# A change to a kernel

A Trainium2 kernel in Tile for eight cores. Each change is traced through the code before it is run; then its result is given, and at the end why.

## The inputs

From the reference program:

~~~python
kernel_name = 'mk_macaron_d1_jaxref_r4_16e6c2'
_drawn_inputs = setup_float32
def setup_float32(seed: int=0):
    np.random.seed(seed)
    _w = jnp.asarray
    def _L0_attn_setup():
        import jax, jax.numpy as jnp
        import numpy as np
        B, T, C = (4, 1024, 256)
        H = 16
        LS = 64
        EPS = 1e-06
        def rmsnorm(x, w):
            xf = x.astype(jnp.float32)
            y = xf * jax.lax.rsqrt(jnp.mean(xf * xf, axis=-1, keepdims=True) + EPS)
            return y.astype(x.dtype) * w
        key = jax.random.key(0)
        k1, k2, k3 = jax.random.split(key, 3)
        x = jax.random.normal(k1, (B, T, C), dtype=jnp.float32)
        w_qkv = jax.random.normal(k2, (C, 3 * C), dtype=jnp.float32) * (1.0 / np.sqrt(C))
        ln_w = jnp.ones((C,), dtype=jnp.float32)
        w_proj = jax.random.normal(k3, (C, C), dtype=jnp.float32) * (1.0 / np.sqrt(C))
        return {'x': x, 'w_qkv': w_qkv, 'ln_w': ln_w, 'w_proj': w_proj}
    _L0_attn_in = _L0_attn_setup()
    def _L0_ffn_setup():
        import jax, jax.numpy as jnp
        import numpy as np
        B, S, H = (4, 512, 256)
        E, K = (8, 2)
        I_R, I_S = (4 * H, 8 * H)
        CAP_FACTOR = 1.25
        SCALE = 1.0
        key = jax.random.key(0)
        ks = jax.random.split(key, 9)
        std = 0.02
        return {'x': jax.random.normal(ks[0], (B, S, H), jnp.float32), 'router_w': std * jax.random.normal(ks[1], (E, H), jnp.float32), 'rg': std * jax.random.normal(ks[2], (E, H, I_R), jnp.float32), 'ru': std * jax.random.normal(ks[3], (E, H, I_R), jnp.float32), 'rd': std * jax.random.normal(ks[4], (E, I_R, H), jnp.float32), 'sg': std * jax.random.normal(ks[5], (H, I_S), jnp.float32), 'su': std * jax.random.normal(ks[6], (H, I_S), jnp.float32), 'sd': std * jax.random.normal(ks[7], (I_S, H), jnp.float32)}
    _L0_ffn_in = _L0_ffn_setup()
    _d = {'L0_attn_x': _L0_attn_in['x'], 'L0_attn_w_qkv': _L0_attn_in['w_qkv'], 'L0_attn_ln_w': _L0_attn_in['ln_w'], 'L0_attn_w_proj': _L0_attn_in['w_proj'], 'L0_ffn_router_w': _L0_ffn_in['router_w'], 'L0_ffn_rg': _L0_ffn_in['rg'], 'L0_ffn_ru': _L0_ffn_in['ru'], 'L0_ffn_rd': _L0_ffn_in['rd'], 'L0_ffn_sg': _L0_ffn_in['sg'], 'L0_ffn_su': _L0_ffn_in['su'], 'L0_ffn_sd': _L0_ffn_in['sd']}
    _x0 = _d['L0_attn_x']
    _d['L0_attn_x'] = jax.random.normal(jax.random.fold_in(jax.random.key(0), 1), (2, 2048, 256), dtype=_x0.dtype)
    del _x0
    return _d
def setup_float32(seed=0):
    import zlib
    import numpy as np
    out = dict(_drawn_inputs(seed))
    spreads = {'L0_attn_ln_w': (1.0, 0.2)}
    factors = {'L0_ffn_router_w': 3.758, 'L0_ffn_rg': 3.293, 'L0_ffn_ru': 3.254, 'L0_ffn_rd': 3.248}
    for name, (base, spread) in spreads.items():
        noise = np.random.default_rng([zlib.crc32(name.encode()), seed]).standard_normal(out[name].shape)
        drawn = base * np.exp(spread * noise) if base else spread * noise
        out[name] = jnp.asarray(drawn.astype(out[name].dtype))
    for name, factor in factors.items():
        out[name] = (out[name] * factor).astype(out[name].dtype)
    return out
def setup_inputs():
    return {k: jnp.asarray(v).astype(jnp.bfloat16) for k, v in setup_float32(0).items()}
~~~

## The kernel

This version passes the check below. Parts that the changes do not touch are left out, as marked.

~~~python
from contextlib import nullcontext
import numpy as np
import ml_dtypes
import concourse.bass as bass
from concourse import mybir
from concourse.replica_groups import get_cc_xor_peer_info
F32 = mybir.dt.float32
BF = mybir.dt.bfloat16
FH = mybir.dt.float16
I32 = mybir.dt.int32
U32 = mybir.dt.uint32
ALU = mybir.AluOpType
ACTF = mybir.ActivationFunctionType
AX = mybir.AxisListType.X
GROUPS = [list(range(8))]
CORE = ("core_a", "core_b", "hbm")
EPS_LN = 1e-5
EPS_ATT = 1e-6
EPS_MOE = float(np.finfo(np.float32).eps)
NEG = -1e30
def input_shard_spec():
    return {
        "L0_attn_x": ("core_a", ("core_b", "hbm"), None),
        "L0_ffn_rg": (CORE, None, None),
        "L0_ffn_ru": (CORE, None, None),
        "L0_ffn_rd": (CORE, None, None),
    }
def _constants():
# ... lines 29 to 37 left out
    before = np.zeros((128, 15, 4, 8), np.float32)
# ... lines 39 to 47 left out
    causal = np.tile(causal1, (1, 8))
# ... lines 49 to 57 left out
    ca = np.concatenate([causal, basel.reshape(128, 1024), np.tile(caust, (1, 4))], axis=1).astype(
# ... lines 59 to 67 left out
    ebase = np.tile(640.0 * e8, 4)
# ... lines 69 to 78 left out
    ).astype(np.float32)
    return [np.ascontiguousarray(a) for a in (cb, ca, ch, cf)]
def kernel(tc, ins, outs):
    nc = tc.nc
# ... lines 83 to 95 left out
    ):
        pid = nc.vector.partition_id()
        xb = pp.tile([128, 4, 256], BF, name="xb")
        xv = x_in[0].rearrange("(t p) c -> p t c", p=128)
        nc.sync.dma_start(out=xb[:, 0:2], in_=xv[:, 0:2])
        nc.sync.dma_start(out=xb[:, 2:4], in_=xv[:, 2:4])
        cb = cp.tile([128, cb_np.shape[1]], BF, name="cb")
        nc.scalar.dma_start(out=cb[:], in_=cb_d[:, :])
        cf = cp.tile([128, cf_np.shape[1]], F32, name="cf")
        nc.scalar.dma_start(out=cf[:], in_=cf_d[:, :])
        ch = cp.tile([128, ch_np.shape[1]], FH, name="ch")
# ... lines 107 to 122 left out
        rw = cp.tile([8, 256], BF, name="rw")
        nc.sync.dma_start(out=rw[:], in_=ins["L0_ffn_router_w"][:, :])
        lnw = cp.tile([128, 2], BF, name="lnw")
        nc.scalar.dma_start(out=lnw[:], in_=ins["L0_attn_ln_w"].rearrange("(k p) -> p k", p=128))
        w_sg = wp.tile([128, 2, 2048], BF, name="w_sg")
        w_su = wp.tile([128, 2, 2048], BF, name="w_su")
        w_sd = wp.tile([128, 16, 256], BF, name="w_sd")
        w_rg = wp.tile([128, 2, 1024], BF, name="w_rg")
        w_ru = wp.tile([128, 2, 1024], BF, name="w_ru")
        w_rd = wp.tile([128, 8, 256], BF, name="w_rd")
        w_qkv = wp.tile([128, 2, 768], BF, name="w_qkv")
        w_pr = wp.tile([128, 2, 256], BF, name="w_pr")
        ca = cp.tile([128, ca_np.shape[1]], BF, name="ca")
# ... lines 136 to 140 left out
        for c in range(4):
            s = slice(c * 512, (c + 1) * 512)
            nc.sync.dma_start(out=w_sg[:, :, s], in_=sg_v[:, :, s])
            nc.sync.dma_start(out=w_su[:, :, s], in_=su_v[:, :, s])
        def hold(w, src):
            nc.gpsimd.tensor_copy(w[(slice(0, 1), 0, slice(0, 1))], src)
        def load_routed(src):
            for w, n in ((w_rg, "rg"), (w_ru, "ru"), (w_rd, "rd")):
                hold(w, src)
                nc.sync.dma_start(out=w[:], in_=ins["L0_ffn_" + n][0].rearrange("(k p) i -> p k i", p=128))
        def load_rest(src):
            hold(w_sd, src)
            nc.sync.dma_start(out=w_sd[:], in_=ins["L0_ffn_sd"].rearrange("(k p) i -> p k i", p=128))
            hold(w_qkv, src)
            nc.sync.dma_start(out=w_qkv[:], in_=ins["L0_attn_w_qkv"].rearrange("(k p) i -> p k i", p=128))
            hold(w_pr, src)
            nc.sync.dma_start(out=w_pr[:], in_=ins["L0_attn_w_proj"].rearrange("(k p) i -> p k i", p=128))
            nc.gpsimd.tensor_copy(ca[0:1, 0:1], src)
            nc.sync.dma_start(out=ca[:], in_=ca_d[:, :])
        scr = cp.tile([128, 1], F32, name="scr")
        zeros = cp.tile([128, 512], BF, name="zeros")
        nc.vector.memset(zeros[:], 0.0)
        def warm(n):
            wps = ps.tile([128, 512], F32, name="wps", tag="gu", bufs=6)
            for _ in range(n):
                nc.tensor.matmul(wps[:], zeros[:, 0:128], zeros[:], start=True, stop=True)
        nc.scalar.activation(scr[:], zeros[:, 0:1], ACTF.Silu)
        rwT = cp.tile([128, 2, 8], BF, name="rwT")
        rsum = cp.tile([128, 8], F32, name="rsum")
        osel = cp.tile([32, 4], BF, name="osel")
        before = cp.tile([32, 8, 32], BF, name="before")
        def router_setup():
            tp = ps.tile([128, 2, 8], BF, name="tp", tag="tp")
            for k in range(2):
                nc.tensor.transpose(tp[:, k, :], rw[:, k * 128 : (k + 1) * 128], ident[0:8, 0:8])
            nc.vector.tensor_copy(rwT[:], tp[:])
            rsp = ps.tile([128, 8], F32, name="rsp", tag="tp")
            for k in range(2):
                nc.tensor.matmul(rsp[:], ones, rwT[:, k, :], start=k == 0, stop=k == 1)
            nc.vector.tensor_copy(rsum[:], rsp[:])
        def core_setup():
            nc.vector.tensor_copy(osel[:], oselc[:, bass.ds(pid * 4, 4)])
            nc.vector.tensor_copy(
                before[:].rearrange("p c x -> p (c x)"), beforec[:, bass.ds((7 - pid) * 32, 256)]
            )
        iotaw = cp.tile([128, 128, 8], FH, name="iotaw")
        hmask = cp.tile([128, 2, 8, 64], FH, name="hmask")
        lnq = cp.tile([128, 2], F32, name="lnq")
        vbd = pp.tile([128, 4, 2, 8, 2, 17], FH, name="vbd")
        every = pp.tile([128, 4, 8, 256], BF, name="every")
        def late_setup():
            nc.vector.tensor_copy(iotaw[:], iota0.unsqueeze(2).broadcast_to((128, 128, 8)))
            with tc.issue_after(pows[-1].ins):
                nc.gpsimd.memset(vbd[:], 0.0)
                nc.gpsimd.memset(vbd[0:64, :, :, :, 0, 16:17], 1.0)
                nc.gpsimd.memset(vbd[64:128, :, :, :, 1, 16:17], 1.0)
            nc.vector.tensor_tensor(lnq[:], lnw[:], lnw[:], ALU.mult)
            nc.vector.tensor_scalar(lnq[:], lnq[:], 0.25, None, ALU.mult)
            for k in range(2):
                nc.vector.tensor_scalar(
                    hmask[:, k].rearrange("p h c -> p (h c)"), hmaskc, lnq[:, k : k + 1], None, ALU.mult
                )
# ... lines 203 to 207 left out
        def powm(out_ap, in_ap, n):
            with tc.high_priority():
                pows.append(nc.gpsimd.tensor_tensor(out_ap, in_ap, mhalf[:, 0:n], ALU.pow))
        def ln_stats(xt, mv, tiles):
            for t in tiles:
                st = wk.tile([128, 6], F32, name="st", tag="st", bufs=4)
                nc.vector.bn_stats(st[:], xt[:, t, :])
                nc.vector.bn_aggr(mv[:, t, :], st[:])
        def ln_rstd(mv, rstd, t0, n):
            ve = wk.tile([128, n], F32, name="ve", tag="ve%d" % n, bufs=4)
            nc.vector.tensor_scalar(ve[:], mv[:, t0 : t0 + n, 1], EPS_LN, None, ALU.add)
            powm(rstd[:, t0 : t0 + n], ve[:], n)
        def ln_apply(xt, xln, mv, rstd, t, eng):
            return eng.tensor_scalar(
                xln, xt[:, t, :], mv[:, t, 0:1], rstd[:, t : t + 1], ALU.subtract, ALU.mult
            )
        def transposed(xln, xlnT, t):
            tp = ps.tile([128, 2, 128], FH, name="tp", tag="tp")
            for k in range(2):
                nc.tensor.transpose(tp[:, k, :], xln[:, t, k * 128 : (k + 1) * 128], identh)
            nc.scalar.copy(xlnT[:, :, t * 128 : (t + 1) * 128], tp[:])
        def glu(w_g, w_u, k_it, rhsT, n, hT):
            for it in range(k_it):
                s = slice(it * 128, (it + 1) * 128)
                gu = ps.tile([128, 2, 256], F32, name="gu", tag="gu", bufs=6)
                for w, o in ((w_g, gu[:, 0, :n]), (w_u, gu[:, 1, :n])):
                    for k in range(2):
                        nc.tensor.matmul(o, w[:, k, s], rhsT[:, k, :n], start=k == 0, stop=k == 1)
                a = wk.tile([128, 512], F32, name="a", tag="silu", bufs=4)
                nc.scalar.activation(a[:, :n], gu[:, 0, :n], ACTF.Silu)
                last = nc.vector.tensor_tensor(hT[:, it, :n], gu[:, 1, :n], a[:, :n], ALU.mult)
            return last
        def ffn(layer, xt, xln, xlnT, mv, rstd, xraw=None, front=None, down_first=0):
            L = str(layer)
            rows = nc.dram_tensor("rows" + L, (128, 8, 1024), FH)
            eo = nc.dram_tensor("eo" + L, (8, 128, 1280), BF)
            b48 = (128, 4, 8)
            b248 = (128, 2, 4, 8)
            lg = wk.tile([128, 4, 8], F32, name="lg")
            mx = pp.tile([128, 4, 8], F32, name="mx", tag="mx")
            is01 = pp.tile([128, 2, 4, 8], F32, name="is01", tag="is01")
            selT = pp.tile([32, 128], BF, name="selT", tag="selT")
            selA = pp.tile([32, 8, 128], BF, name="selA", tag="selA")
            hS = pp.tile([128, 16, 512], BF, name="hS", tag="hS")
            xg = wk.tile([128, 5, 256], FH, name="xg")
            idx = wk.tile([128, 2, 4], I32, name="idx")
            wv = wk.tile([128, 2, 4], F32, name="wv")
            d = {}
            def router_logits():
                lp = ps.tile([128, 4, 8], F32, name="lp", tag="tp")
                for t in range(4):
                    ts = slice(t * 128, (t + 1) * 128)
                    for k in range(2):
                        src = xlnT if xraw is None else xraw
                        nc.tensor.matmul(lp[:, t, :], src[:, k, ts], rwT[:, k, :], start=k == 0, stop=k == 1)
                d["lp"] = lp
            def router_offset():
                mw = wk.tile([128, 4, 8], F32, name="mw")
                nc.vector.tensor_tensor(
                    mw[:], mv[:, :, 0:1].broadcast_to(b48), rsum[:].unsqueeze(1).broadcast_to(b48), ALU.mult
                )
                d["mw"] = mw
            def router_top2():
                if xraw is None:
                    nc.vector.tensor_copy(lg[:], d["lp"][:])
                else:
                    nc.vector.tensor_tensor(lg[:], d["lp"][:], d["mw"][:], ALU.subtract)
                mi = wk.tile([128, 4, 8], U32, name="mi")
                for t in range(4):
                    nc.vector.max(mx[:, t, :], lg[:, t, :])
                for t in range(4):
                    nc.vector.max_index(mi[:, t, :], mx[:, t, :], lg[:, t, :])
                nc.vector.tensor_tensor(
                    is01[:],
                    iota8.unsqueeze(1).unsqueeze(2).broadcast_to(b248),
                    mi[:, :, 0:2].rearrange("p t s -> p s t").unsqueeze(3).broadcast_to(b248),
                    ALU.is_equal,
                )
                sel = wk.tile([128, 4, 8], BF, name="sel")
                d["sel"] = sel
                nc.vector.tensor_tensor(sel[:], is01[:, 0], is01[:, 1], ALU.add)
            def selection_transposed():
                sel = d["sel"]
                sT = ps.tile([32, 128], F32, name="sT", tag="tp")
                nc.tensor.matmul(sT[:], sel[:].rearrange("p t e -> p (t e)"), ident, start=True, stop=True)
                nc.vector.tensor_copy(selT[:], sT[:])
            def send():
                with tc.collective(
                    replica_groups=GROUPS, shared_outs=[selA[:], rows[:, :, :]], sems=2, stream="sel"
                ) as cc:
                    inc = cc.remote_dma_broadcast_einops(
                        selA[:], selT[:], remote_sem=cc.sems[0], repeat="R p f -> S p R f"
                    )
                    inc2 = cc.remote_dma_broadcast_einops(
                        rows[:, :, :],
                        xln[:].rearrange("p t c -> p (t c)"),
                        remote_sem=cc.sems[1],
                        repeat="R p f -> S p R f",
                    )
                    cc.wait_inc(cc.sems[0], inc, acquire=[selA[:]])
                    cc.wait_inc(cc.sems[1], inc2, acquire=[rows[:, :, :]])
                if layer == 0:
                    load_routed(selA[0:1, 7, 0:1])
            def own_column():
                op = ps.tile([128, 8, 4], F32, name="op", tag="tp")
                for c in range(8):
                    nc.tensor.matmul(op[:, c, :], selA[:, c, :], osel[:], start=True, stop=True)
                own = wk.tile([128, 32], BF, name="own")
                nc.vector.tensor_copy(own[:], op[:].rearrange("p c t -> p (c t)"))
                d["own"] = own
            def own_places():
                own = d["own"]
                pp2 = ps.tile([128, 2, 32], F32, name="pp2", tag="tp")
                nc.tensor.matmul(pp2[:, 0, :], ones, own[:], start=True, stop=True)
                nc.tensor.matmul(pp2[:, 1, :], tri2, own[:], start=True, stop=True)
                scn = wk.tile([128, 32], F32, name="scn")
                nc.vector.tensor_tensor_scan(scn[:], scanm, pp2[:, 0, :], 0.0, ALU.mult, ALU.add)
                val = wk.tile([128, 32], I32, name="val")
                nc.vector.scalar_tensor_tensor(val[:], scn[:], 4095.0, pp2[:, 1, :], ALU.add, ALU.add)
                lo_i = wk.tile([128, 32], I32, name="lo_i")
                nc.vector.tensor_scalar(lo_i[:], val[:], 127, None, ALU.bitwise_and)
                hi = wk.tile([128, 32], I32, name="hi")
                nc.vector.tensor_scalar(hi[:], val[:], 7, None, ALU.arith_shift_right)
                lo = wk.tile([128, 32], FH, name="lo")
                nc.vector.tensor_copy(lo[:], lo_i[:])
                hoh = wk.tile([128, 5, 32], FH, name="hoh")
# ... lines 334 to 340 left out
                rh = wk.tile([128, 5, 32], FH, name="rh")
                nc.vector.tensor_tensor(rh[:], hoh[:], rowid.unsqueeze(1).broadcast_to(b532), ALU.mult)
                d["lo"], d["rh"] = lo, rh
                d["lp2"] = ps.tile([128, 5], F32, name="lp2", tag="tp")
            def one_hot(jb):
                oh = wk.tile([128, 128, 8], FH, name="oh", tag="oh", bufs=4)
                nc.vector.tensor_tensor(
                    oh[:],
                    iotaw[:],
                    d["lo"][:, jb * 8 : jb * 8 + 8].unsqueeze(1).broadcast_to((128, 128, 8)),
                    ALU.is_equal,
                )
                d["oh", jb] = oh
            def place(jb):
                for j in range(8 * jb, 8 * jb + 8):
                    nc.tensor.matmul(
                        d["lp2"][:], d["oh", jb][:, :, j % 8], d["rh"][:, :, j], start=j == 0, stop=j == 31
                    )
            def fetch():
                lst = wk.tile([128, 5], I32, name="lst")
                nc.vector.tensor_scalar(lst[:], d["lp2"][:], 2048.0, None, ALU.add)
                rows_v = rows[:, :, :].rearrange("p c (t f) -> (p c t) f", t=4)
                for i in range(5):
                    nc.gpsimd.indirect_dma_start(
                        out=xg[:, i, :],
                        out_offset=None,
                        in_=rows_v,
                        in_offset=bass.IndirectOffsetOnAxis(ap=lst[:, i : i + 1], axis=0),
                    )
                if layer == 0:
                    load_rest(xg[0:1, 4, 0:1])
            ua = {}
            def pe(it, c0=0, n=512):
                s = slice(it * 128, (it + 1) * 128)
                if n == 256:
                    gu = ps.tile([128, 2, 256], F32, name="gu", tag="gu", bufs=6)
                    g, u = gu[:, 0, :], gu[:, 1, :]
                else:
                    g = ps.tile([128, 512], F32, name="g", tag="gu", bufs=6)[:]
                    u = ps.tile([128, 512], F32, name="u", tag="gu", bufs=6)[:]
                for w, o in ((w_sg, g), (w_su, u)):
                    for k in range(2):
                        nc.tensor.matmul(o, w[:, k, s], xlnT[:, k, c0 : c0 + n], start=k == 0, stop=k == 1)
                a = wk.tile([128, 512], F32, name="a", tag="silu", bufs=4)
                nc.scalar.activation(a[:, :n], g, ACTF.Silu)
                ua[it, c0] = (u, a)
            def mul(it, c0=0, n=512):
                u, a = ua.pop((it, c0))
                nc.vector.scalar_tensor_tensor(hS[:, it, c0 : c0 + n], u, 0.5, a[:, :n], ALU.mult, ALU.mult)
            def token_scale():
                ms = wk.tile([128, 4], F32, name="ms")
                nc.vector.tensor_tensor(ms[:], rstd[:], rstd[:], ALU.mult)
                nc.vector.tensor_tensor(ms[:], ms[:], mv[:, :, 1], ALU.mult)
                nc.vector.tensor_scalar(ms[:], ms[:], EPS_MOE, None, ALU.add)
                r2 = wk.tile([128, 4], F32, name="r2")
                powm(r2[:], ms[:], 4)
                d["r2"] = r2
            def combine_weights():
                r2 = d["r2"]
                if xraw is not None:
                    nc.vector.tensor_tensor(r2[:], r2[:], rstd[:], ALU.mult)
                dd = wk.tile([128, 4], F32, name="dd")
                nc.vector.tensor_tensor(dd[:], mx[:, :, 0], mx[:, :, 1], ALU.subtract)
                nc.vector.tensor_tensor(dd[:], dd[:], r2[:], ALU.mult)
                th = wk.tile([128, 4], F32, name="th")
                nc.scalar.activation(th[:], dd[:], ACTF.Tanh, scale=0.5)
                hw = wk.tile([128, 2, 4], F32, name="hw")
                d["th"], d["hw"] = th, hw
            def carry():
                cap = ps.tile([32, 128], F32, name="cap", tag="tp")
                for c in range(8):
                    nc.tensor.matmul(cap[:], before[:, c, :], selA[:, c, :], start=c == 0, stop=c == 7)
                d["cap"] = cap
            def token_places():
                th, hw = d["th"], d["hw"]
                nc.vector.tensor_scalar(hw[:, 0], th[:], 0.25, 0.25, ALU.mult, ALU.add)
                nc.vector.tensor_scalar(hw[:, 1], th[:], -0.25, 0.25, ALU.mult, ALU.add)
                car = wk.tile([32, 1], F32, name="car")
                nc.vector.tensor_reduce(car[:], d["cap"][:], AX, ALU.add)
                posT = wk.tile([32, 128], F32, name="posT")
                nc.vector.tensor_tensor_scan(posT[:], onesf[0:32, :], selT[:], car[:], ALU.mult, ALU.add)
                posh = wk.tile([32, 128], FH, name="posh")
                nc.vector.tensor_scalar(posh[:], posT[:], -1.0, 1000.0, ALU.add, ALU.min)
                d["posh"] = posh
            def token_index():
                pt2 = ps.tile([128, 32], FH, name="pt2", tag="tp")
                nc.tensor.transpose(pt2[:], d["posh"][:], identh[0:32, 0:32])
                po = wk.tile([128, 32], I32, name="po")
                nc.vector.tensor_copy(po[:], pt2[:])
                hio = wk.tile([128, 32], I32, name="hio")
                nc.vector.tensor_scalar(hio[:], po[:], 7, None, ALU.arith_shift_right)
                va = wk.tile([128, 4, 8], F32, name="va")
                nc.vector.tensor_scalar(va[:].rearrange("p t e -> p (t e)"), po[:], 640.0, None, ALU.is_lt)
                r1 = wk.tile([128, 32], F32, name="r1")
                nc.vector.scalar_tensor_tensor(r1[:], hio[:], -639.0, ebase, ALU.mult, ALU.add)
                va2 = wk.tile([128, 2, 4, 8], F32, name="va2")
                nc.vector.tensor_tensor(va2[:], is01[:], va[:].unsqueeze(1).broadcast_to(b248), ALU.mult)
                ro = wk.tile([128, 4, 8], F32, name="ro")
                nc.vector.scalar_tensor_tensor(
                    ro[:].rearrange("p t e -> p (t e)"), po[:], 5.0, r1[:], ALU.mult, ALU.add
                )
                vs = wk.tile([128, 2, 4], F32, name="vs")
                nc.vector.tensor_reduce(vs[:], va2[:], AX, ALU.add)
                rr = wk.tile([128, 2, 4, 8], F32, name="rr")
                nc.vector.tensor_tensor(rr[:], va2[:], ro[:].unsqueeze(1).broadcast_to(b248), ALU.mult)
                nc.vector.tensor_tensor(wv[:], d["hw"][:], vs[:], ALU.mult)
                idxf = wk.tile([128, 2, 4], F32, name="idxf")
                nc.vector.tensor_reduce(idxf[:], rr[:], AX, ALU.add)
                nc.vector.tensor_copy(idx[:], idxf[:])
            ordered = tc.manual_schedule(engines={mybir.EngineType.PE, mybir.EngineType.DVE})
            with ordered:
                if layer == 0:
                    start, normalise, transpose = front
                    start()
                    router_offset()
                    router_logits()
                    warm(3)
                    normalise()
                    router_top2()
                    transpose()
                    selection_transposed()
                    send()
                    core_setup()
                    pe(0)
                    late_setup()
                    pe(1)
                    token_scale()
                    mul(0)
                    own_column()
                    pe(2)
                    mul(1)
                    own_places()
                    pe(3)
                    one_hot(0)
                    one_hot(1)
                    mul(2)
                    pe(4)
                    place(0)
                    place(1)
                    one_hot(2)
                    one_hot(3)
                    mul(3)
                    pe(5)
                    place(2)
                    place(3)
                    mul(4)
                    fetch()
                    for it in range(6, 16):
                        pe(it)
                        mul(it - 1)
                        if it == 8:
                            carry()
                        if it == 9:
                            combine_weights()
                        if it == 10:
                            token_places()
                    mul(15)
                else:
                    half = [(it, 0, 256) for it in range(16)] + [(it, 256, 256) for it in range(16)]
                    done = [0, 0]
                    def ahead(n, lag=3):
                        for _ in range(n):
                            pe(*half[done[0]])
                            done[0] += 1
                            behind(lag)
                    def behind(lag):
                        while done[1] < done[0] - lag:
                            mul(*half[done[1]])
                            done[1] += 1
                    ahead(6)
                    router_logits()
                    ahead(2)
                    router_top2()
                    ahead(2, 4)
                    selection_transposed()
                    send()
                    token_scale()
                    ahead(4)
                    own_column()
                    behind(2)
                    ahead(1)
                    own_places()
                    ahead(1)
                    one_hot(0)
                    one_hot(1)
                    ahead(2)
                    place(0)
                    place(1)
                    one_hot(2)
                    one_hot(3)
                    ahead(2)
                    place(2)
                    place(3)
                    behind(2)
                    fetch()
                    ahead(4, 2)
                    carry()
                    combine_weights()
                    ahead(2, 2)
                    token_places()
                    ahead(6, 1)
                    behind(0)
            acc = {}
            def down(t):
                dp = ps.tile([128, 256], F32, name="dp", tag="gu", bufs=6)
                acc[t] = dp
                if xraw is not None:
                    nc.tensor.matmul(dp[:], ident, xt[:, t, :], start=True, stop=False)
                for k in range(16):
                    nc.tensor.matmul(
                        dp[:],
                        hS[:, k, t * 128 : (t + 1) * 128],
                        w_sd[:, k, :],
                        start=k == 0 and xraw is None,
                        stop=False,
                    )
            for t in range(down_first):
                down(t)
            token_index()
            wdiag = pp.tile([128, 4, 2, 128], FH, name="wdiag", tag="wdiag")
            for t in range(4):
                for i in range(2):
                    nc.gpsimd.tensor_scalar(wdiag[:, t, i, :], identh, wv[:, i, t : t + 1], None, ALU.mult)
            eos = pp.tile([128, 5, 256], BF, name="eos", tag="eos")
            chunks = ((0, 2), (2, 2), (4, 1))
            with tc.collective(
                replica_groups=GROUPS, shared_outs=[eo[:, :, :]], sems=len(chunks), stream="eo"
            ) as cc:
                for ch_, (i0, ni) in enumerate(chunks):
                    n = ni * 128
                    xgT = wk.tile([128, 2, 256], FH, name="xgT", tag="xgT")
                    tp = ps.tile([128, 2, 256], FH, name="tp", tag="tp")
                    for i in range(ni):
                        for k in range(2):
                            nc.tensor.transpose(
                                tp[:, k, i * 128 : (i + 1) * 128],
                                xg[:, i0 + i, k * 128 : (k + 1) * 128],
                                identh,
                            )
                    nc.scalar.copy(xgT[:, :, :n], tp[:, :, :n])
                    hR = wk.tile([128, 8, 256], BF, name="hR", tag="hR")
                    last = glu(w_rg, w_ru, 8, xgT, n, hR)
                    for i in range(ni):
                        ep = ps.tile([128, 256], F32, name="ep", tag="gu", bufs=6)
                        for k in range(8):
                            nc.tensor.matmul(
                                ep[:], hR[:, k, i * 128 : (i + 1) * 128], w_rd[:, k, :], start=k == 0, stop=k == 7
                            )
                        nc.scalar.copy(eos[:, i0 + i, :], ep[:])
                    fs = slice(i0 * 256, (i0 + ni) * 256)
                    inc = cc.remote_dma_broadcast_einops(
                        eo[:, :, fs],
                        eos[:, i0 : i0 + ni, :].rearrange("p i f -> p (i f)"),
                        remote_sem=cc.sems[ch_],
                        repeat="R p f -> S R p f",
                    )
                    cc.wait_inc(cc.sems[ch_], inc, acquire=[eo[:, :, fs]])
            eo_v = eo[:, :, :].rearrange("e p (i f) -> (e p i) f", f=256)
            def gather(t):
                yg = wk.tile([128, 2, 256], BF, name="yg", tag="yg", bufs=4)
                for i in range(2):
                    nc.gpsimd.indirect_dma_start(
                        out=yg[:, i, :],
                        out_offset=None,
                        in_=eo_v,
                        in_offset=bass.IndirectOffsetOnAxis(ap=idx[:, i, t : t + 1], axis=0),
                    )
                return yg
            def combine(t, yg):
                for i in range(2):
                    nc.tensor.matmul(acc[t][:], wdiag[:, t, i, :], yg[:, i, :], start=False, stop=i == 1)
                return acc[t]
            return gather, combine, down
        def attention(t, xp, xt, xnew, mv, rstd):
            xl = wk.tile([128, 1, 256], FH, name="xl", bufs=4)
            st = wk.tile([128, 6], F32, name="st", tag="st", bufs=4)
            with tc.issue_after(applied[t - 1].ins) if t >= 2 else nullcontext():
                nc.vector.bn_stats(st[:], xp[:])
            nc.vector.bn_aggr(mv[:, t, :], st[:])
            nc.scalar.copy(xt[:, t, :], xp[:])
            if t == 0:
                nc.scalar.activation(scr[:], mv[:, t, 0:1], ACTF.Exp, scale=0.0)
            ln_rstd(mv, rstd, t, 1)
            pows_at[t] = pows[-1]
            yield
            applied[t] = ln_apply(xt, xl[:, 0, :], mv, rstd, t, nc.vector)
            tp = ps.tile([128, 2, 128], FH, name="tp", tag="tp")
            for k in range(2):
                nc.tensor.transpose(tp[:, k, :], xl[:, 0, k * 128 : (k + 1) * 128], identh)
            xT = wk.tile([128, 2, 256], FH, name="xT", bufs=4)
            nc.scalar.copy(
                xT[:].rearrange("p k (g r c) -> p (k g) r c", g=2, r=2),
                tp[:].rearrange("p k (g c) -> p (k g) c", g=2).unsqueeze(2).broadcast_to((128, 4, 2, 64)),
            )
            yield
            qk = ps.tile([128, 512], F32, name="qk", tag="gu", bufs=6)
            for k in range(2):
                nc.tensor.matmul(qk[:], xT[:, k, 64:192], w_qkv[:, k, 0:512], start=k == 0, stop=k == 1)
            ssq = wk.tile([128, 2], F32, name="ssq", bufs=4)
            sqj = wk.tile([128, 256], BF, name="sqj", bufs=4)
            for i in range(2):
                nc.scalar.activation(
                    sqj[:], qk[:, i * 256 : (i + 1) * 256], ACTF.Square, accum_out=ssq[:, i : i + 1]
                )
            rqk = wk.tile([128, 2], F32, name="rqk", bufs=4)
# ... lines 646 to 648 left out
            vp = ps.tile([128, 2, 256], F32, name="vp", tag="gu", bufs=6)
# ... lines 650 to 662 left out
            for hp in range(2):
                r = slice(64 * hp, 64 * hp + 64)
                nc.scalar.copy(
                    vbd[r, vb, :, :, hp, 0:16].rearrange("p g a d -> p (g a) d"), vv[r, :, hp, :]
                )
            yield
            qkn = wk.tile([128, 512], FH, name="qkn", bufs=3)
            nc.vector.tensor_scalar(qkn[:, 0:256], qk[:, 0:256], rqk[:, 0:1], None, ALU.mult)
            nc.scalar.activation(qkn[:, 256:512], qk[:, 256:512], ACTF.Copy, scale=rqk[:, 1:2])
            tq = ps.tile([128, 4, 128], FH, name="tq", tag="tp")
            for i in range(4):
                nc.tensor.transpose(tq[:, i, :], qkn[:, i * 128 : (i + 1) * 128], identh)
            qkT = wk.tile([128, 4, 128], FH, name="qkT", bufs=4)
            nc.scalar.copy(qkT[:], tq[:])
            yield
            kbd = wk.tile([128, 2, 2, 8, 64], FH, name="kbd", bufs=3)
            for k, gs, eng in ((0, slice(0, 2), nc.vector), (1, slice(0, 2), nc.vector)):
                shape = (128, gs.stop - gs.start, 8, 64)
                eng.tensor_tensor(
# ... lines 682 to 686 left out
            nm = wk.tile([128, 16], F32, name="nm", bufs=4)
            for k in range(2):
                S = ps.tile([128, 512], F32, name="S", tag="gu", bufs=6)
# ... lines 690 to 701 left out
                )
            yield
            nmb = wk.tile([128, 2, 16], BF, name="nmb", bufs=4)
            nc.vector.tensor_copy(nmb[:, 0, :], nm[:])
            nc.vector.tensor_tensor(nmb[:, 1, :], nm[:], nmb[:, 0, :], ALU.subtract)
            nt = ps.tile([128, 128], F32, name="nt", tag="tp")
# ... lines 708 to 711 left out
            PT = wk.tile([128, 8, 128], FH, name="PT", bufs=3)
            for k in range(2):
                ST = ps.tile([128, 4, 128], F32, name="ST", tag="gu", bufs=6)
                for a in range(4):
                    for g in range(2):
                        nc.tensor.matmul(
                            ST[:, a, 64 * g : 64 * g + 64],
                            kbd[:, k, g, 2 * a : 2 * a + 2, :].rearrange("p h c -> p (h c)"),
                            qkT[:, k, 64 * g : 64 * g + 64],
                            start=a == 0 and g == 0,
                            stop=False,
                            skip_group_check=True,
                        )
                for a in range(4):
                    nc.tensor.matmul(
                        ST[:, a, :], basel[:, 4 * k + a, :], baser[0:96, t, :], start=False, stop=True,
                        skip_group_check=True,
                    )
                nc.scalar.activation(PT[:, 4 * k : 4 * k + 4, :], ST[:], ACTF.Exp)
            yield
            if t == 3:
                nc.scalar.activation(scr[:], PT[:, 0, 0:1], ACTF.Silu)
                warm(2)
            yp = ps.tile([128, 8, 34], F32, name="yp", tag="gu", bufs=6)
            for a in range(8):
                for g in range(2):
                    nc.tensor.matmul(
                        yp[64 * g : 64 * g + 64, a, :],
                        PT[:, a, 64 * g : 64 * g + 64],
                        vbd[:, vb, g, a].rearrange("p h d -> p (h d)"),
                        start=True,
                        stop=True,
                    )
            ypv = yp[:].rearrange("p a (h d) -> p (a h) d", h=2)
            rec = wk.tile([128, 16], F32, name="rec", bufs=4)
            nc.vector.reciprocal(rec[:], ypv[:, :, 16])
            y = wk.tile([128, 16, 16], FH, name="y", bufs=4)
            nc.vector.tensor_tensor(
                y[:], ypv[:, :, 0:16], rec[:].unsqueeze(2).broadcast_to((128, 16, 16)), ALU.mult
            )
            yield
            if t >= 2:
                warm(2)
            ty = ps.tile([128, 2, 128], FH, name="ty", tag="tp")
            yf = y[:].rearrange("p h d -> p (h d)")
            for k in range(2):
                nc.tensor.transpose(ty[:, k, :], yf[:, k * 128 : (k + 1) * 128], identh)
            yT = wk.tile([128, 2, 128], FH, name="yT", bufs=4)
            nc.scalar.copy(yT[:], ty[:])
            op = ps.tile([128, 256], F32, name="op", tag="gu", bufs=6)
            for k in range(2):
                nc.tensor.matmul(op[:], yT[:, k, :], w_pr[:, k, :], start=k == 0, stop=k == 1)
            nc.vector.tensor_tensor(xnew[:, t, :], op[:], xt[:, t, :], ALU.add)
            yield
        def pipeline(gens, skew):
            live = [True] * len(gens)
            step = 0
            while any(live):
                for i, g in enumerate(gens):
                    if live[i] and step >= i * skew:
                        try:
                            next(g)
                        except StopIteration:
                            live[i] = False
                step += 1
        x1 = pp.tile([128, 4, 256], F32, name="x1")
        x2 = pp.tile([128, 4, 256], F32, name="x2")
        x3 = pp.tile([128, 4, 256], BF, name="x3")
        xln = [pp.tile([128, 4, 256], FH, name="xln%d" % i) for i in range(2)]
        xlnT = [pp.tile([128, 2, 512], FH, name="xlnT%d" % i) for i in range(2)]
        mv = [pp.tile([128, 4, 2], F32, name="mv%d" % i) for i in range(3)]
        rstd = [pp.tile([128, 4], F32, name="rstd%d" % i) for i in range(3)]
        xraw = pp.tile([128, 2, 512], BF, name="xraw")
        def start():
            warm(5)
            for h in range(2):
                ln_stats(xb, mv[0], range(2 * h, 2 * h + 2))
                ln_rstd(mv[0], rstd[0], 2 * h, 2)
            for t in range(4):
                tp = ps.tile([128, 2, 128], BF, name="tp", tag="tp")
                for k in range(2):
                    nc.tensor.transpose(tp[:, k, :], xb[:, t, k * 128 : (k + 1) * 128], ident)
                nc.scalar.copy(xraw[:, :, t * 128 : (t + 1) * 128], tp[:])
                if t % 2 == 1:
                    warm(3)
            router_setup()
            warm(3)
        def normalise0():
            for t in range(4):
                ln_apply(xb, xln[0][:, t, :], mv[0], rstd[0], t, nc.vector)
        def transposed0():
            for t in range(4):
                transposed(xln[0], xlnT[0], t)
        gather0, combine0, down0 = ffn(0, xb, xln[0], xlnT[0], mv[0], rstd[0], xraw, (start, normalise0, transposed0))
        x1p = {}
        yg0 = {t: gather0(t) for t in range(2)}
        with tc.manual_schedule(engines={mybir.EngineType.PE}):
            for t in range(3):
                down0(t)
            x1p[0] = combine0(0, yg0[0])
            down0(3)
            x1p[1] = combine0(1, yg0[1])
        def middle(t):
            if t >= 2:
                with tc.issue_after(pows_at[t - 2].ins), tc.issue_after(last_v[t - 2].ins):
                    x1p[t] = combine0(t, gather0(t))
            xp = x1p[t]
            yield from attention(t, xp, x1, x2, mv[1], rstd[1])
            ln_stats(x2, mv[2], [t])
            ln_rstd(mv[2], rstd[2], t, 1)
            yield
            ln_apply(x2, xln[1][:, t, :], mv[2], rstd[2], t, nc.vector)
            transposed(xln[1], xlnT[1], t)
        pipeline([middle(t) for t in range(4)], 1)
        gather1, combine1, down1 = ffn(1, x2, xln[1], xlnT[1], mv[2], rstd[2], down_first=2)
        ov = out.rearrange("b s c -> (b s) c").rearrange("(r t p) c -> p t r c", r=8, p=128)
        for t in range(2, 4):
            down1(t)
        with tc.collective(replica_groups=GROUPS, shared_outs=[every[:]], sems=4, stream="out") as cc:
            ygs = [gather1(t) for t in range(4)]
            for t in range(4):
                xp = combine1(t, ygs[t])
                nc.vector.tensor_tensor(x3[:, t, :], xp[:], x2[:, t, :], ALU.add)
            for arm in tc.SwitchCoreId([mybir.EngineType.Pool, mybir.EngineType.SP], n=256):
                rank = arm.logical % 8
                peer = get_cc_xor_peer_info(arm.logical, rank, node_id_4=arm.node_id_4)
                for t in range(4):
                    cc.remote_dma(
                        every[:, t, rank, :],
                        x3[:, t, :],
                        remote_sem=cc.sems[t],
                        pid=peer.peer_pid,
                        routing_id=peer.peer_routing_id,
                        dma_engine_mask=peer.peer_dma_mask,
                    )
                if rank == 0:
                    total = 0
                    for r in range(8):
                        src = get_cc_xor_peer_info(arm.logical + r, r, node_id_4=arm.node_id_4)
                        total += src.peer_dma_mask.bit_count()
                    for t in range(4):
                        cc.wait_inc(cc.sems[t], total, acquire=[every[:, t]])
                    for t in range(4):
                        nc.sync.dma_start(out=ov[:, t], in_=every[:, t])
~~~

## The check

Each version is built for the chip and then run in the instruction-level simulator with its race detector on. The run must end, and the outputs must be finite and agree with the reference within bounds. A version can fail by a data race, a semaphore race, a deadlock, NaN or inf, wrong values, a read of memory that it has not written, or a refusal by the build. The simulator fills memory that was never written with NaN and refuses most reads of bytes that still belong to an earlier tile. Tile gives a tile its slot at its first write; tiles of one tag take their slots in the order in which the code first writes them, while other ready work may be reordered; a deadlock over slots is found when the kernel is built.

## Change 1, to the kernel above

~~~diff
--- before.py
+++ after.py
@@ -447,6 +447,23 @@
                 idxf = wk.tile([128, 2, 4], F32, name="idxf")
                 nc.vector.tensor_reduce(idxf[:], rr[:], AX, ALU.add)
                 nc.vector.tensor_copy(idx[:], idxf[:])
+            half = [(it, 0, 256) for it in range(16)] + [(it, 256, 256) for it in range(16)]
+            done = [0, 0]
+            total = len(half)
+            def ahead(n, lag=3):
+                for _ in range(n):
+                    pe(*half[done[0]])
+                    done[0] += 1
+                    behind(lag)
+            def behind(lag):
+                while done[1] < done[0] - lag:
+                    mul(*half[done[1]])
+                    done[1] += 1
+            if layer == 1:
+                n = yield
+                while n:
+                    ahead(n, 2)
+                    n = yield
             ordered = tc.manual_schedule(engines={mybir.EngineType.PE, mybir.EngineType.DVE})
             with ordered:
                 if layer == 0:
@@ -464,7 +481,6 @@
                     pe(0)
                     late_setup()
                     pe(1)
-                    token_scale()
                     mul(0)
                     own_column()
                     pe(2)
@@ -488,33 +504,14 @@
                     for it in range(6, 16):
                         pe(it)
                         mul(it - 1)
-                        if it == 8:
-                            carry()
-                        if it == 9:
-                            combine_weights()
-                        if it == 10:
-                            token_places()
                     mul(15)
                 else:
-                    half = [(it, 0, 256) for it in range(16)] + [(it, 256, 256) for it in range(16)]
-                    done = [0, 0]
-                    def ahead(n, lag=3):
-                        for _ in range(n):
-                            pe(*half[done[0]])
-                            done[0] += 1
-                            behind(lag)
-                    def behind(lag):
-                        while done[1] < done[0] - lag:
-                            mul(*half[done[1]])
-                            done[1] += 1
-                    ahead(6)
                     router_logits()
                     ahead(2)
                     router_top2()
                     ahead(2, 4)
                     selection_transposed()
                     send()
-                    token_scale()
                     ahead(4)
                     own_column()
                     behind(2)
@@ -534,11 +531,7 @@
                     behind(2)
                     fetch()
                     ahead(4, 2)
-                    carry()
-                    combine_weights()
-                    ahead(2, 2)
-                    token_places()
-                    ahead(6, 1)
+                    ahead(total - done[0], 1)
                     behind(0)
             acc = {}
             def down(t):
@@ -556,6 +549,10 @@
                     )
             for t in range(down_first):
                 down(t)
+            token_scale()
+            carry()
+            combine_weights()
+            token_places()
             token_index()
             wdiag = pp.tile([128, 4, 2, 128], FH, name="wdiag", tag="wdiag")
             for t in range(4):
@@ -610,7 +607,7 @@
                 for i in range(2):
                     nc.tensor.matmul(acc[t][:], wdiag[:, t, i, :], yg[:, i, :], start=False, stop=i == 1)
                 return acc[t]
-            return gather, combine, down
+            yield gather, combine, down
         def attention(t, xp, xt, xnew, mv, rstd):
             xl = wk.tile([128, 1, 256], FH, name="xl", bufs=4)
             st = wk.tile([128, 6], F32, name="st", tag="st", bufs=4)
@@ -742,6 +739,8 @@
                         start=True,
                         stop=True,
                     )
+            if t == 3:
+                second.send(2)
             ypv = yp[:].rearrange("p a (h d) -> p (a h) d", h=2)
             rec = wk.tile([128, 16], F32, name="rec", bufs=4)
             nc.vector.reciprocal(rec[:], ypv[:, :, 16])
@@ -762,6 +761,8 @@
             for k in range(2):
                 nc.tensor.matmul(op[:], yT[:, k, :], w_pr[:, k, :], start=k == 0, stop=k == 1)
             nc.vector.tensor_tensor(xnew[:, t, :], op[:], xt[:, t, :], ALU.add)
+            if t == 3:
+                second.send(2)
             yield
         def pipeline(gens, skew):
             live = [True] * len(gens)
@@ -802,7 +803,7 @@
         def transposed0():
             for t in range(4):
                 transposed(xln[0], xlnT[0], t)
-        gather0, combine0, down0 = ffn(0, xb, xln[0], xlnT[0], mv[0], rstd[0], xraw, (start, normalise0, transposed0))
+        gather0, combine0, down0 = next(ffn(0, xb, xln[0], xlnT[0], mv[0], rstd[0], xraw, (start, normalise0, transposed0)))
         x1p = {}
         yg0 = {t: gather0(t) for t in range(2)}
         with tc.manual_schedule(engines={mybir.EngineType.PE}):
@@ -811,6 +812,8 @@
             x1p[0] = combine0(0, yg0[0])
             down0(3)
             x1p[1] = combine0(1, yg0[1])
+        second = ffn(1, x2, xln[1], xlnT[1], mv[2], rstd[2], down_first=2)
+        next(second)
         def middle(t):
             if t >= 2:
                 with tc.issue_after(pows_at[t - 2].ins), tc.issue_after(last_v[t - 2].ins):
@@ -819,11 +822,13 @@
             yield from attention(t, xp, x1, x2, mv[1], rstd[1])
             ln_stats(x2, mv[2], [t])
             ln_rstd(mv[2], rstd[2], t, 1)
+            if t == 3:
+                second.send(3)
             yield
             ln_apply(x2, xln[1][:, t, :], mv[2], rstd[2], t, nc.vector)
             transposed(xln[1], xlnT[1], t)
         pipeline([middle(t) for t in range(4)], 1)
-        gather1, combine1, down1 = ffn(1, x2, xln[1], xlnT[1], mv[2], rstd[2], down_first=2)
+        gather1, combine1, down1 = second.send(0)
         ov = out.rearrange("b s c -> (b s) c").rearrange("(r t p) c -> p t r c", r=8, p=128)
         for t in range(2, 4):
             down1(t)
@@ -852,4 +857,6 @@
                     for t in range(4):
                         cc.wait_inc(cc.sems[t], total, acquire=[every[:, t]])
                     for t in range(4):
-                        nc.sync.dma_start(out=ov[:, t], in_=every[:, t])
+                        for h in range(2):
+                            rs = slice(4 * h, 4 * h + 4)
+                            nc.sync.dma_start(out=ov[:, t, rs], in_=every[:, t, rs])
~~~

### Trace

1. The diff, in order.
 - In `ffn`, `half`, `done`, `ahead` and `behind` move up, `total = 32` is new, and layer 1 yields and runs `ahead(n, 2)` on demand (tags `gu` and `silu`; tiles `hS` and `xlnT`).
 - `token_scale`, `carry`, `combine_weights` and `token_places` leave the ordered block and run before `token_index` (tag `tp`, tiles `r2`, `hw`, `posh`).
 - The leading `ahead(6)` goes, and the last one becomes `ahead(total - done[0], 1)`.
 - `return` becomes `yield`.
 - `attention` gains `second.send(2)` twice for t == 3, and `middle` gains `second.send(3)`.
 - Layer 0 uses `next(ffn(...))`. `second` is created before the pipeline and finished by `send(0)`.
 - The output DMA is split into two rank halves.

2. Generator mechanics. For layer 0, `if layer == 1` is false, so `next` runs straight to `yield gather, combine, down`. The temporary generator is then closed at that yield, which lies outside every `with`, and the closures survive. For layer 1, `next(second)` stops at `n = yield`. Each send runs `ahead(n, 2)` and stops again. `send(0)` leaves the loop and reaches the tuple. `second` is bound before `pipeline` runs. The Python protocol holds.

3. Count of `pe` calls in layer 1. The sends give 2 + 2 + 3 = 7. Then come 2, 2, 4, 1, 1, 2, 2 and 4, which is 18, so `done[0]` is 25. The final `ahead(32 - 25, 1)` adds 7 and ends at 32. `behind(0)` drains the muls. All 32 entries are produced once, so no index runs past `half`.

4. Slots of `gu`. At the first send, `pe(0)` and `pe(1)` each take one `gu` tile, and with lag 2 no mul follows. At the second send, `pe(2)` is followed by `mul(0)` and `pe(3)` by `mul(1)`. At most three early tiles are open at once while a new one is written, beside `yp` or `op` of the last token tile. With six buffers, `yp` is released by the `rec` and `y` reads, which need no later `gu` tile. `hS` of layer 0 is last read by `down0(3)`, before the pipeline, so layer 1's `hS` can take a shared slot. No cycle appears.

5. Sources of the early `pe`. `half[0]` is `(0, 0, 256)`, so the line `nc.tensor.matmul(o, w[:, k, s], xlnT[:, k, c0 : c0 + n], ...)` reads `xlnT[1][:, k, 0:256]`. Those columns come from `transposed(xln[1], xlnT[1], t)`, whose copy is `nc.scalar.copy(xlnT[:, :, t * 128 : (t + 1) * 128], tp[:])`. Token tile 0 gives columns 0:128 and token tile 1 gives 128:256. Question: have both been written in code order when the first send runs?

6. Segments of `middle(t)`, by the printed yields:
 - 1: statistics and power
 - 2: `xT`
 - 3: `qk` to `vbd`
 - 4: `qkT`
 - 5: `kbd` to `nm`
 - 6: `PT`
 - 7: `yp`, then the first send for t == 3, then `y`
 - 8: `ty` and `xnew`, then the second send
 - 9: `ln_stats` and `ln_rstd`, then the third send
 - 10: `ln_apply` and `transposed`

 With skew 1, generator i first runs at step i, so segment s of generator t runs at step t + s - 1. First step: step 0 runs t=0 segment 1. Middle: step 5 runs t=0 segment 6, t=1 segment 5, t=2 segment 4 and t=3 segment 3.

7. Step 9, in list order. t=0 runs segment 10, so `transposed(..., 0)` writes columns 0:128. t=1 runs segment 9, which has statistics only. t=2 runs segment 8. t=3 runs segment 7 and makes the first send. `transposed(..., 1)` belongs to t=1 segment 10, at step 10. So `pe(0, 0, 256)` and `pe(1, 0, 256)` are written into the program one step before columns 128:256 of `xlnT[1]` have any writer.

8. Could an omitted line shift this? Lines 646–648, 650–662 and others in `attention` are left out. An extra yield there, before `yp`, would add the same number of segments to every t: t=3's `yp` would come at step 9 + m and t=1's last segment at 10 + m. The one-step gap remains. Could reordering by the scheduler repair it? Tile derives dependencies from access history in traced order, so the later ScalarE copy to 128:256 is a write after read and must follow these matmuls. The order is enforced the wrong way round, and it is not a race.

9. What the bytes hold. `xlnT[1]` is a distinct tile named `xlnT1`, allocated once. Its only earlier write is columns 0:128, at step 9. Columns 128:256 have not been written, for either k. Four matmuls in each of two `pe` calls use them as moving operand, and their output columns 128:256 feed Silu and `hS[:, 0:2, 128:256]`. The second send, at step 10, comes after t=1's segment 10 in the loop, so `pe(2)` and later calls are properly fed. The third send, at step 11, likewise. Nothing recomputes the first two.

10. The moved routing pieces. `token_scale` needs `rstd` and `mv`, complete by then. `combine_weights` reads `mx` and `r2`, with `r2` written just before. `carry` reads `selA`, acquired in `send`, and `before`, written in `core_setup`. `token_places` reads `cap`, `hw` and `selT`. `late_setup` takes `pows[-1]` before the old `token_scale` position, so it still names the layer-0 statistics power. Each producer precedes its reader.

11. Output DMA. `every[:, t, rs]` is [128, 4, 256] and matches `ov[:, t, rs]`. Both halves, 0:4 and 4:8, follow the `wait_inc` that acquires `every[:, t]`. They cover disjoint bytes, so they need no mutual order.

12. Forecast. The generator, slots, moved routing and output split are sound. The fault is certain on every schedule: the first `second.send(2)` reads columns 128:256 of `xlnT[1]` one pipeline step before their write. That is a read of never-written memory.

Verdict before the run: it reads memory that it has not written, or goes out of bounds (chance of passing: 4 in 100).

### Result

The version read memory that it had not written, or went out of bounds.

~~~text
concourse.bass_interp.WorkerFailure: Worker process crashed during simulation: 1 (exit code 1), 2 (exit code 1), 3 (exit code 1), 4 (exit code 1), 5 (exit code 1), 6 (exit code 1), 7 (exit code 1), 8 (exit code 1)
Worker 1 raised RuntimeError: Attempt to read data for sbuf tensor xlnT1_160 (id: 38) accessed memory that's partially uninitialized
(The other workers' errors are in this exception's `raised`, and on stderr.)
~~~

## Trying a fix

Steps 7 and 9 hold: `xlnT1_160` in the message is `xlnT[1]`, whose columns 128:256 the step-9 send reads unwritten. In step 10, token tile 1 writes them before token tile 3's segment 8, so this send belongs there, before `ty`; the two later sends already follow it.

~~~diff
--- before.py
+++ after.py
@@ -740,6 +740,4 @@
                         stop=True,
                     )
-            if t == 3:
-                second.send(2)
             ypv = yp[:].rearrange("p a (h d) -> p (a h) d", h=2)
             rec = wk.tile([128, 16], F32, name="rec", bufs=4)
@@ -752,4 +750,6 @@
             if t >= 2:
                 warm(2)
+            if t == 3:
+                second.send(2)
             ty = ps.tile([128, 2, 128], FH, name="ty", tag="tp")
             yf = y[:].rearrange("p h d -> p (h d)")
~~~

Columns 0:256 now have both writers in code order before any early `pe`. The count stays 7 + 18 + 7 = 32. Two open `gu` tiles, `op` and the next early tile fit six buffers, and three early `silu` tiles fit four. The remaining risk is a fault in the moved routing calls that the failed read hid; their producers all come earlier. Chance of passing: 88 in 100.

The patched version passed the check.

The run confirms that moving the first send past the `yield` closes the read, and that the moved routing calls hid no second fault; the patched version was not run on a chip. The patch cures the fault. It gives up one pipeline step of earliness: the first two `pe` calls now follow token tile 1's `transposed` and the kept `warm(2)`. All 32 `pe` calls and both later sends stay, and no other printed place needs mending.

## Why change 1 failed

The rule comes from Tile's dependency tracking: dependencies follow traced order, so a copy traced after the matmuls becomes a write after read and cannot feed them. Before the change, the leading `ahead(6)` ran inside layer 1's `ffn`, called only after `pipeline` had returned, so every column block of `xlnT[1]` had its writer. A chip (not run) would be harmed too: whatever bytes SBUF held would enter `hS` columns 128:256 for the first two `it`, and nothing recomputes them.

The trace in hindsight. The forecast was right. Steps 6 and 7 decided it, by placing the first send one pipeline step before the writer of columns 128:256. One detail of step 10 is false and decides nothing: `token_places` reads `th` and writes `hw[:, 0]` and `hw[:, 1]`; it takes nothing from `hw`.

Steps 6 and 8 rested partly on left-out lines of `attention`; step 8's argument that extra yields before `yp` shift every generator alike covers that doubt. The patched version, with the send moved, supports the count that pipeline step 10 is late enough. Its pass also clears, for the simulator, the generator protocol, moved routing and split output DMA of steps 2, 10 and 11, and the slots of step 4 except for the first two early tiles beside `yp`, since the patch traces them after the reads of `yp`.

To carry over. When work is hoisted into a skewed generator pipeline, tabulate the step at which each token tile's last write is traced, and check that every column the hoisted matmul reads has its writer traced earlier.
